# A change to a kernel

A Trainium2 kernel in raw Bass. Each change is traced through the code before it is run; then its result is given, and at the end why.

## The inputs

From the reference program:

~~~python
kernel_name = 'mk_metaformer_d1_conv_nchw384_r2_755444'
~~~

The reference program's inputs, by name, type and shape:

~~~text
x: float32 [16, 192, 32, 32]
L0_conv_weight: float32 [192, 1, 7, 7]
L0_ffn_W1: float32 [768, 192]
L0_ffn_b1: float32 [768]
L0_ffn_W2: float32 [192, 768]
L0_ffn_b2: float32 [192]
~~~

## The kernel

This version passes the check below. Parts that the changes do not touch are left out, as marked.

~~~python
import concourse.bass as bass
from concourse import mybir
from contextlib import ExitStack
F32 = mybir.dt.float32
F16 = mybir.dt.float16
ALU = mybir.AluOpType
ACT = mybir.ActivationFunctionType
AX = mybir.AxisListType
RMAX = bass.bass_isa.ReduceOp.max
P = 128
B, C, H, W = 16, 192, 32, 32
PIX = H * W
HID = 4 * C
KS, PAD = 7, 3
GROUPS = 5
C1 = C - P
HALF = PIX // 2
QTR = HALF // 2
RB = 4
NB = H // RB
NN = B * NB
PAIRS = B // 2
SG = 16
NSG = C // SG
BLK = NN * SG
CG = 4
NCG = C // CG
UW = 64
NQ = 3 * RB
WW = CG * NQ * W
KW = CG // 2 * KS * W
KP = 8
XSC = 16.0
QB, QEPS = 128.0, 1e-5
CLIP = 127.99999237060547
MT = HID // P
RP1 = HID // GROUPS // 3
RP2 = C // GROUPS
FT = (B // GROUPS * GROUPS) * 2
GT = FT // GROUPS
OW = HALF + QTR
WTN = (3 * HID + MT * C) // 2 + C
PREP = 15
ARENA = 52544
YR, Y2R = 9, 8
YC = 3
KEPT = 4
LAGA = GT
LAGH = LAGA + 1
LAG2 = LAGH + 1
LAGE = LAG2 + 1
LAGF = LAGE + GT
MF = 1
VBLK = {k: (0, 1, 2, 3, 8, 9, 10) if k < PAIRS - 2 else tuple(range(9)) for k in range(PAIRS)}
BATCH = ((0, 2), (2, 6), (6, 10), (10, 12), (12, 15))
BSTEP = (-2, -1, 0, 1, 2)
FREED = {3: 2, 4: 3, 5: 3, 6: 4, 7: 5, 8: 5}
THIRD, FOURTH = 5, 26
BUFS = [(0, 1, 0, 1, 0, 2)[u] if u <= THIRD else (1, 0, 2)[u % 3] if u < FOURTH else (3, 2, 1, 0)[(u - FOURTH) % 4]
        for u in range(NCG)]
ROOM = {THIRD: 3, FOURTH: 23}
def build(nc, x, cw, w1, b1, w2, b2, out):
    ctx = ExitStack()
    with ctx:
        arena = ctx.enter_context(nc.sbuf_tensor("arena", [P, ARENA], F32))
        def view(at, words, dt=F32):
            v = arena[:, at:at + words]
            return v if dt == F32 else v.bitcast(dt)
        def sb(name, shape, dt=F32):
            return ctx.enter_context(nc.sbuf_tensor(name, shape, dt))
        def sem(name):
            return ctx.enter_context(nc.semaphore(name))
        kz_d = nc.dram_tensor("kz_d", (NCG, W, CG * KS * W), F32).ap()
        park_d = nc.dram_tensor("park_d", (2 * (B - KEPT), P, RB * C), F32).ap()
        X1 = view(0, NN * C).rearrange("p (n c) -> p n c", n=NN)
        XB = NN * C
        XN = view(XB, C * NN).rearrange("p (c n) -> p c n", c=C)
        R = XB + C * NN
        PW = 3 * PIX
        nat = [view(at, PW).rearrange("p (s n) -> p s n", s=3) for at in (XB - 2 * NB * C, R)]
        KX = view(2 * 2 * NB * C, W * KW)[0:2 * NCG].rearrange("p (w s a u) -> p w s a u", w=W, s=CG // 2, a=KS)
# ... lines 82 to 84 left out
        WF = [view(at, WW) for at in wb_at]
        WB = [w.rearrange("p (c d m) -> p d c m", d=3, c=CG) for w in WF]
        at = XB + WW
        WT = view(at, WTN)
        W1A, W1M, W1Q = [WT[:, i * HID // 2:(i + 1) * HID // 2].bitcast(F16) for i in range(3)]
        W2T = WT[:, 3 * HID // 2:WTN - C].bitcast(F16).rearrange("p (m c) -> p m c", m=MT)
        W2F = WT[:, WTN - C:WTN]
        at += WTN
        w1w = view(at, GROUPS * 3 * C).rearrange("p (g n) -> p g n", g=GROUPS)
        at += GROUPS * 3 * C
# ... lines 95 to 98 left out
        TT = view(XB, 2 * 3 * HALF // 2, F16).rearrange("p (r k n) -> p r k n", r=2, k=3)
        assert 3 * HALF <= WW
        at = XB + WW + WTN
        TN = view(at, 2 * RB * C).rearrange("p (r j c) -> p r j c", r=2, j=RB)
# ... lines 103 to 107 left out
        XL = [view(at + i * C * RB, C * RB).rearrange("p (n c) -> p n c", n=RB) for i in range(3)]
        at += 3 * C * RB
        XF = [view(at + i * C * RB, C * RB).rearrange("p (n c) -> p n c", n=RB) for i in range(2)]
        at += 2 * C * RB
        HI = view(at, (MT - MF) * HALF, F16).rearrange("p (r m n) -> p r m n", r=2, m=MT - MF)
        SA = view(at, NN * 6).rearrange("p (n k) -> p n k", n=NN)
        assert at + NN * 6 <= XB + 8 * BLK and at >= XB + 4 * BLK
        at += (MT - MF) * HALF
        YB = at
        at = ARENA - P - P // 2
        assert YB + YC * MT * HALF <= at and R + PW <= at and R + 2 * WW <= at
        ones, ident = view(at, P), view(at + P, P // 2, F16)
        KK = 2 * KS * KS
        kraw, kacc = [view(7 * 2 * NB * C - (2 - k) * KK, KK)[0:2 * NCG].rearrange("p (s a b) -> p s a b", s=CG // 2, a=KS)
                      for k in range(2)]
        identf = sb("identf", [P, P])
# ... lines 124 to 126 left out
        ST = sb("ST", [P, 2 * NB, 6])
        DF = sb("DF", [P, 2 * NB])
        SM = sb("SM", [P, NN])
        VR = sb("VR", [P, NN])
        wsum = sb("wsum", [P, 2 * GROUPS])
        wmean = sb("wmean", [P, 2 * GROUPS])
        am = sb("am", [P, GT])
        am2 = sb("am2", [P, GT])
        gm = sb("gm", [P, 10])
        bank = [ctx.enter_context(nc.psum_tensor(f"bank{i}", [P, 512], F32)) for i in range(8)]
        cps = bank[0:4]
        t1a = bank[4][:, 0:480].bitcast(F16)
        t1b = bank[5][:, 0:480].bitcast(F16)
        t2 = [bank[2 + m // 3][:, (m % 3) * 96:(m % 3) * 96 + 95].bitcast(F16).rearrange("p (g q) -> p g q", g=GROUPS)
              for m in range(MT)]
        m1p = bank[0:2]
        m2a, m2b = bank[2], bank[3]
        tA, tB = bank[4], bank[5]
        xA, xB = bank[6], bank[7]
        consts = sem("consts"); zeroed = sem("zeroed"); ld_k = sem("ld_k"); ker_step = sem("ker_step")
        st_ker = [sem(f"st_ker{i}") for i in range(W // KP)]
        ld_x = [sem(f"ld_x{i}") for i in range(2)]
        tr1 = sem("tr1"); ev_x = sem("ev_x")
# ... lines 150 to 158 left out
        tnv = sem("tnv"); trP = sem("trP"); trQ = sem("trQ"); thi = sem("thi"); tlo = sem("tlo")
        mm1 = sem("mm1"); ev1 = sem("ev1"); amx = sem("amx")
        gmx = sem("gmx"); gall = sem("gall"); gsc_t = sem("gsc_t"); gsc = sem("gsc")
        gelu = sem("gelu"); hi2 = sem("hi2"); lo2 = sem("lo2")
        mm2 = [sem("mm2a"), sem("mm2b")]; ev2 = sem("ev2"); amx2 = sem("amx2")
        gmx2 = sem("gmx2"); gall2 = sem("gall2"); gsc2_t = sem("gsc2_t"); gsc2 = sem("gsc2")
        xps = sem("xps"); fin = sem("fin"); f15 = sem("f15")
        st_o = [sem(f"st_o{i}") for i in range(Y2R)]; st_f15 = sem("st_f15")
        block = ctx.enter_context(nc.Block())
        def x1half(h, parked):
            return X1[:, RB * h:RB * h + RB, :] if parked is None or h < 2 * KEPT else parked
        def yslot(u):
            r = u % YR
            at = YB + r * MT * HALF if r < YC else KEPT * NB * C + (r - YC) * MT * HALF
            return view(at, MT * HALF).rearrange("p (g n) -> p g n", n=QTR)
        def low_half(u, m0, m1):
            y = yslot(u)[:, 2 * m0:2 * m1, :].bitcast(F16)
            return y.rearrange("p g (n e) -> p g n e", e=2)[:, :, :, 0]
        def hib(u, m0, m1):
            return HI[:, u % 2, m0 - MF:m1 - MF, :].rearrange("p m (h n) -> p (m h) n", n=QTR)
        def conv_out_parts(g):
            return X1[:, :, g * CG:(g + 1) * CG], cps[g % 4][:, :].rearrange("p (c n) -> p n c", c=CG)
        def uses(u):
            return BUFS[:u + 1].count(BUFS[u])
        def user_before(u):
            return max((k for k in range(u) if BUFS[k] == BUFS[u]), default=-1)
        def mean1(k):
            return SM[:, 2 * NB * (k % 3):2 * NB * (k % 3 + 1)]
        def var1(k):
            return VR[:, 2 * NB * (k % 3):2 * NB * (k % 3 + 1)]
        KER_STEPS = 8 + W + 1
        def unit_pieces(k):
            return [i for i in range(W // KP) if i * KP * KW < (k - 1) * 2 * NB * C and (i + 1) * KP * KW > (k - 2) * 2 * NB * C]
        def batch_of(i):
            return next(k for k, (a, z) in enumerate(BATCH) if a <= i < z)
        def taken(i):
            return batch_of(i) + 1
        def load_bands(q, u, rows):
            q.wait_ge(blank, 1 if u < THIRD else 2 if u < FOURTH else 3)
            if user_before(u) >= 0:
                q.wait_ge(conv, user_before(u) + 1)
            for r in rows:
                dst = WF[BUFS[u]][r * W:(r + 1) * W].rearrange("p (c q) -> p c q", c=CG)
                q.dma_start(dst[:, :, (r + 1) * W:(r + 1 + KS) * W], kz_d[u].rearrange("w (c q) -> w c q", c=CG)) \
                    .then_inc(ld_wb[BUFS[u]], 16)
# ... lines 204 to 208 left out
            def load_x(k):
                t = nat[k % 2]
                sp.dma_start(t[:, 0:2, :], x[2 * k:2 * k + 2, 0:P, :].rearrange("b c n -> c b n")).then_inc(ld_x[k % 2], 16)
                for e in range(2):
                    sp.dma_start(t[e * C1:(e + 1) * C1, 2, :], x[2 * k + e, P:C, :]).then_inc(ld_x[k % 2], 16)
# ... lines 214 to 234 left out
            def bring_on(h):
                sp.dma_start(XL[h % 3].rearrange("p n c -> p (n c)"), park_d[h - 2 * KEPT]).then_inc(ld_l[h % 3], 16)
            def bring_back(h):
                sp.dma_start(XF[h % 2].rearrange("p n c -> p (n c)"), park_d[h - 2 * KEPT]).then_inc(ld_f[h % 2], 16)
            def store(u, slot, done):
                b, half = u // 2, u % 2
                sp.dma_start(out[b, 0:P, half * HALF:(half + 1) * HALF], Y2[:, slot, 0:HALF]).then_inc(done, 16)
                for e in range(2):
                    at = half * HALF + e * QTR
                    sp.dma_start(out[b, P:C, at:at + QTR], Y2[e * C1:(e + 1) * C1, slot, HALF:OW]).then_inc(done, 16)
# ... lines 245 to 269 left out
        def _(pool):
            def diagonal(m):
                pool.affine_select(out=m, in_=m, compare_op=ALU.not_equal, fill=1.0, base=0,
                                   pattern=[[-1, P]], channel_multiplier=1).then_inc(consts, 1)
            pool.memset(identf[:, :], 0.0).then_inc(consts, 1)
            pool.wait_ge(consts, 1)
            diagonal(identf[:, :])
            pool.memset(eps[:, 0:1], 1e-6).then_inc(consts, 1)
            pool.memset(eps[:, 1:2], 1e-5 / (XSC * XSC)).then_inc(consts, 1)
            pool.memset(KX[:, W // 2:], 0.0).then_inc(zeroed, 1)
            pool.memset(ident, 0.0).then_inc(consts, 1)
            pool.wait_ge(consts, 5)
            diagonal(ident)
            pool.memset(ones, 1.0).then_inc(consts, 1)
            pool.wait_ge(tr1, NB * PAIRS)
            pool.memset(view(R, 2 * WW), 0.0).then_inc(blank, 1)
            pool.wait_ge(conv, ROOM[THIRD])
            pool.memset(WF[2], 0.0).then_inc(blank, 1)
            pool.wait_ge(conv, ROOM[FOURTH])
            pool.memset(WF[3], 0.0).then_inc(blank, 1)
            for s in range(FT + LAGF):
                if 1 <= s <= FT and s % GT == 0:
                    g = s // GT - 1
                    pool.wait_ge(gmx, g + 1)
                    pool.partition_all_reduce(gm[:, 1:2], gm[:, 0:1], P, RMAX).then_inc(gall, 1)
                u = s - LAGE
                if 0 <= u < FT and u % GT == GT - 1:
                    pool.wait_ge(gmx2, u // GT + 1)
                    pool.partition_all_reduce(gm[:, 7:8], gm[:, 6:7], P, RMAX).then_inc(gall2, 1)
        @block.scalar
        def _(act):
            act.dma_start(b1s[:, :], b1.rearrange("(m p) -> p m", p=P), allow_slow_non_contiguous=True).then_inc(ld_b, 16)
            act.dma_start(b2s[:, 0:1], b2[0:P].rearrange("(p o) -> p o", o=1)).then_inc(ld_b, 16)
            for e in range(2):
                act.dma_start(b2s[e * C1:(e + 1) * C1, 1:2], b2[P:C].rearrange("(p o) -> p o", o=1)).then_inc(ld_b, 16)
            act.wait_ge(consts, 4)
            def bring(k):
# ... lines 307 to 319 left out
            def deviation(k):
                act.wait_ge(var, k + 1)
                v = var1(k)
                act.activation(v, v, ACT.Sqrt, bias=eps[:, 0:1], scale=1.0 / C).then_inc(sd, 1)
            def normal1(k):
                act.wait_ge(nm, k + 1)
                for n in range(2 * NB):
                    if n not in VBLK[k]:
                        b = 2 * NB * k + n
                        last = act.activation(XN[:, :, b], X1[:, b, :], ACT.Identity, bias=mean1(k)[:, n:n + 1],
                                              scale=var1(k)[:, n:n + 1])
                last.then_inc(xnA, 1)
# ... lines 332 to 338 left out
            def sign(dst, src, mean):
                act.activation(dst, src, ACT.Sign, bias=mean, scale=1.0).then_inc(prep_sign, 1)
# ... lines 341 to 358 left out
            def x_alone(h):
                act.wait_ge(xps, h + 1)
                act.activation(Y2[:, Y2R - 2 + h, 0:HALF], xA[:, :], ACT.Copy).then_inc(f15, 1)
                act.activation(Y2[:, Y2R - 2 + h, HALF:OW], xB[:, 0:QTR], ACT.Copy).then_inc(f15, 1)
            def deviation2(k):
                a, z = BATCH[k]
                cols = slice(a * NB, z * NB)
                act.wait_ge(var, PAIRS + k + 1)
                act.activation(VR[:, cols], VR[:, cols], ACT.Sqrt, bias=eps[:, 1:2],
                               scale=1.0 / (C * XSC * XSC)).then_inc(sd, 1)
            def token_high(h):
                if h >= 2:
                    act.wait_ge(mm1, MT * (h - 1))
                act.wait_ge(trP, h + 1)
                act.activation(TT[:, h % 2, 0, :], tA[:, :], ACT.Copy).then_inc(thi, 1)
                act.wait_ge(trQ, h + 1)
                act.activation(TT[:, h % 2, 1, :], tB[:, :], ACT.Copy).then_inc(thi, 1)
            def hidden(s, m):
                c = s * MT + m
                act.wait_ge(mm1, c + 1)
                if m == 0:
                    if s >= YR:
                        act.wait_ge(mm2[1], s - YR + 1)
                    elif s >= YC:
                        act.wait_ge(st_pk[KEPT // 2 + s - YC], 16)
                        act.wait_ge(f15, 4)
                        act.wait_ge(var, PAIRS + FREED[s])
                act.activation(yslot(s)[:, 2 * m:2 * m + 2, :], m1p[c % 2][:, :].rearrange("p (h n) -> p h n", h=2),
                               ACT.Identity, bias=b1s[:, m:m + 1], scale=1.0).then_inc(ev1, 1)
            def gelus(u, part):
                act.wait_ge(gsc, u // GT + 1)
                y = yslot(u)[:, 4 * part:4 * part + 4, :]
                act.activation(y, y, ACT.Gelu, scale=gm[:, 5:6]).then_inc(gelu, 1)
            def high(u, part):
                if part == 0 and u >= 2:
                    act.wait_ge(mm2[1], u - 1)
                act.wait_ge(gelu, 3 * u + part + 1)
                m0, m1 = max(MF, 2 * part), 2 * part + 2
                act.activation(hib(u, m0, m1), yslot(u)[:, 2 * m0:2 * m1, :], ACT.Copy).then_inc(hi2, 1)
            def result(u, part):
                if part == 0:
                    if u >= Y2R:
                        act.wait_ge(st_o[u % Y2R], 48 * (u // Y2R))
                    elif u >= Y2R - 2:
                        act.wait_ge(st_f15, 48 * (u - Y2R + 3))
                    act.wait_ge(mm2[0], u + 1)
                    act.activation(Y2[:, u % Y2R, 0:HALF], m2a[:, :], ACT.Identity, bias=b2s[:, 0:1], scale=1.0).then_inc(ev2, 1)
                else:
                    act.wait_ge(mm2[1], u + 1)
                    act.activation(Y2[:, u % Y2R, HALF:OW], m2b[:, 0:QTR], ACT.Identity, bias=b2s[:, 1:2], scale=1.0) \
                        .then_inc(ev2, 1)
            for s in range(-2, FT + LAGF):
                if s == -2:
                    x_alone(0)
                    x_alone(1)
                if s == -2:
                    deviation2(0)
                u, k, w = s - LAGA, s - LAGH, s - LAGE
                if 0 <= w < FT:
                    result(w, 0)
                for m in range(MT):
                    if 0 <= s < FT:
                        hidden(s, m)
                    if m in (0, 1, 3) and 0 <= k < FT:
                        high(k, min(m, 2))
                    if m == 0 and 0 <= w < FT:
                        result(w, 1)
                    if m == 2 and 0 <= s + 1 < FT:
                        token_high(s + 1)
                    if m >= 4 and 0 <= u < FT:
                        gelus(u, m - 4)
                    for b in range(1, len(BATCH)):
                        if BSTEP[b] + 1 == s and m == 3:
                            deviation2(b)
                if 0 <= u < FT:
                    gelus(u, 2)
        @block.vector
        def _(dve):
            v = nc.vector
            dve.wait_ge(ld_k, 32)
            rev = slice(None, None, -1)
            def rot(s, k):
                w = kraw[:, s, :, :]
                if k == 1:
                    return w[:, :, rev].rearrange("p a b -> p b a")
                if k == 2:
                    return w[:, rev, rev]
                return w[:, rev, :].rearrange("p a b -> p b a")
            n = 0
            for k in (1, 2, 3):
                for s in range(2):
                    v.tensor_tensor(out=kacc[:, s, :, :], in0=(kraw if k == 1 else kacc)[:, s, :, :], in1=rot(s, k),
                                    op=ALU.add).then_inc(ker_step, 1)
                n += 2
                dve.wait_ge(ker_step, n)
# ... lines 454 to 463 left out
            MIX = 15
            def have(kk):
                k = max(0, kk - PAIRS)
                return min(kk, PAIRS) * 2 * NB + sum(q - p for p, q in BATCH[:k]) * NB
# ... lines 468 to 477 left out
            def stats1(k):
                if k >= 3:
                    dve.wait_ge(xnA, k - 2)
                    dve.wait_ge(xnV, k - 2)
                for j in range(NB):
                    dve.wait_ge(ev_x, NB * k + j + 1)
                    for n in (j, j + NB):
                        v.bn_stats(ST[:, n, :], X1[:, 2 * NB * k + n, :]).then_inc(bn, 1)
                merge(k, ST[:, 0:2 * NB, :], DF[:, 0:2 * NB], mean1(k), var1(k))
            def normal1(k):
                mul, add = var1(k), mean1(k)
                dve.wait_ge(sd, k + 1)
                v.reciprocal(mul, mul).then_inc(rs, 1)
                dve.wait_ge(rs, k + 1)
                v.tensor_tensor(out=add, in0=add, in1=mul, op=ALU.mult).then_inc(nm, 1)
                dve.wait_ge(nm, k + 1)
                for n in VBLK[k]:
                    b = 2 * NB * k + n
                    last = v.tensor_scalar(XN[:, :, b], X1[:, b, :], mul[:, n:n + 1], add[:, n:n + 1], ALU.mult, ALU.add)
                last.then_inc(xnV, 1)
# ... lines 498 to 502 left out
            def weight_sums(q):
                dve.wait_ge(ld_w, 32 * GROUPS)
                v.reduce_sum(wsum[0:RP1, q:q + 1], w1w[0:RP1, q, :], axis=AX.X).then_inc(prep_sum, 1)
                v.reduce_sum(wsum[0:RP2, GROUPS + q:GROUPS + q + 1], w2w[0:RP2, q, :], axis=AX.X).then_inc(prep_sum, 1)
            def weight_means():
                dve.wait_ge(prep_tot, 1)
                v.tensor_scalar(wmean[:, 0:GROUPS], bank[4][:, 0:GROUPS], -1.0 / (3 * RP1 * C), None, ALU.mult) \
                    .then_inc(prep_mean, 1)
                v.tensor_scalar(wmean[:, GROUPS:], bank[4][:, GROUPS:2 * GROUPS], -1.0 / (RP2 * HID), None, ALU.mult) \
                    .then_inc(prep_mean, 1)
                dve.wait_ge(ld_b, 64)
                v.tensor_scalar(b1s[:, :], b1s[:, :], XSC, None, ALU.mult).then_inc(bias_step, 1)
            def weight_copies(part):
                dve.wait_ge(prep_t, part + 1)
                n = GROUPS * 3 * RP1
                if part == 0:
                    for dst in (W1A, W1M, W1Q):
                        v.memset(dst[:, n:], 0.0).then_inc(prep_done, 1)
                    for dst, src, ch in ((W1A, t1a, slice(0, P)), (W1Q, t1b, slice(0, P)), (W1M, t1a, slice(0, C1)),
                                         (W1M, t1b, slice(C1, P))):
                        o = dst[ch, 0:n].rearrange("p (g q r) -> p g r q", g=GROUPS, r=3)
                        i = src[ch, :].rearrange("p (g r q) -> p g r q", g=GROUPS, r=3)[:, :, :, 0:RP1]
                        v.tensor_copy(o, i).then_inc(prep_done, 1)
                else:
                    v.memset(W2T[:, :, GROUPS * RP2:], 0.0).then_inc(prep_done, 1)
                    v.memset(W2F[:, GROUPS * RP2:], 0.0).then_inc(prep_done, 1)
                    for m in range(MF):
                        v.tensor_copy(W2F[:, 0:GROUPS * RP2].rearrange("p (g q) -> p g q", g=GROUPS),
                                      t2[m]).then_inc(prep_done, 1)
                    for m in range(MF, MT):
                        v.tensor_copy(W2T[:, m, 0:GROUPS * RP2].rearrange("p (g q) -> p g q", g=GROUPS),
                                      t2[m]).then_inc(prep_done, 1)
            def lower_statistics(a, z):
                for n in range(a, z):
                    v.bn_stats(SA[:, n, :], X1[:, n, 0:P]).then_inc(bnA, 1)
            per = NN // 16
            for g in range(NCG):
                dve.wait_ge(conv, g + 1)
                dst, src = conv_out_parts(g)
                v.tensor_tensor(out=dst, in0=src, in1=dst, op=ALU.add).then_inc(cev, 1)
                if g == 32:
                    dve.wait_ge(cev, P // CG)
# ... lines 545 to 589 left out
            def scales(k):
                a, z = BATCH[k]
                cols = slice(a * NB, z * NB)
                dve.wait_ge(sd, PAIRS + k + 1)
                v.reciprocal(VR[:, cols], VR[:, cols]).then_inc(rs, 1)
                dve.wait_ge(rs, PAIRS + k + 1)
                v.tensor_tensor(out=SM[:, cols], in0=SM[:, cols], in1=VR[:, cols], op=ALU.mult).then_inc(nm, 1)
            def normal(h):
                i, half = h // 2, h % 2
                dve.wait_ge(nm, PAIRS + taken(i))
                if i >= KEPT:
                    dve.wait_ge(ld_l[h % 3], 16 * ((h - 2 * KEPT) // 3 + 1))
                if h >= 2:
                    dve.wait_ge(trQ, h - 1)
                x1 = x1half(h, XL[h % 3])
                for jj in range(RB):
                    n = RB * h + jj
                    last = v.tensor_scalar(TN[:, h % 2, jj, :], x1[:, jj, :], VR[:, n:n + 1], SM[:, n:n + 1], ALU.mult, ALU.add)
                last.then_inc(tnv, 1)
            def token_low(h):
                t = TT[:, h % 2, :, :]
                dve.wait_ge(thi, 2 * h + 2)
                v.tensor_tensor(out=t[:, 2, :], in0=tB[:, :], in1=t[:, 1, :], op=ALU.subtract).then_inc(tlo, 1)
                dve.wait_ge(tlo, 2 * h + 1)
                v.tensor_tensor(out=t[0:C1, 1, :], in0=tA[0:C1, :], in1=t[0:C1, 0, :], op=ALU.subtract).then_inc(tlo, 1)
            def low(u, part):
                dve.wait_ge(hi2, 3 * u + (2 if part == 0 else 3))
                m0, m1 = (MF, MT // 2) if part == 0 else (MT // 2, MT)
                v.tensor_tensor(out=low_half(u, m0, m1), in0=yslot(u)[:, 2 * m0:2 * m1, :], in1=hib(u, m0, m1),
                                op=ALU.subtract).then_inc(lo2, 1)
            def largest(u):
                dve.wait_ge(ev1, MT * (u + 1))
                v.tensor_reduce(am[:, u % GT:u % GT + 1], yslot(u), AX.XY, ALU.max, apply_absolute_value=True).then_inc(amx, 1)
                if u % GT == GT - 1:
                    g = u // GT + 1
                    dve.wait_ge(amx, u + 1)
                    v.tensor_reduce(gm[:, 0:1], am[:, :], AX.X, ALU.max).then_inc(gmx, 1)
                    dve.wait_ge(gall, g)
                    v.tensor_scalar(gm[:, 2:3], gm[:, 1:2], 1.0 / XSC, QEPS, ALU.mult, ALU.add).then_inc(gsc_t, 1)
                    v.reciprocal(gm[:, 3:4], gm[:, 1:2]).then_inc(gsc_t, 1)
                    dve.wait_ge(gsc_t, 4 * g - 2)
                    v.reciprocal(gm[:, 2:3], gm[:, 2:3]).then_inc(gsc_t, 1)
                    dve.wait_ge(gsc_t, 4 * g - 1)
                    v.tensor_scalar(gm[:, 4:5], gm[:, 2:3], QB / XSC, None, ALU.mult).then_inc(gsc_t, 1)
                    dve.wait_ge(gsc_t, 4 * g)
                    if g >= 2:
                        dve.wait_ge(gelu, 3 * GT * (g - 1))
                    v.tensor_scalar(gm[:, 5:6], gm[:, 3:4], CLIP, gm[:, 4:5], ALU.mult, ALU.min).then_inc(gsc, 1)
            def largest2(u):
                dve.wait_ge(ev2, 2 * (u + 1))
                v.tensor_reduce(am2[:, u % GT:u % GT + 1], Y2[:, u % Y2R, :], AX.X, ALU.max,
                                apply_absolute_value=True).then_inc(amx2, 1)
                if u % GT == GT - 1:
                    dve.wait_ge(amx2, u + 1)
                    v.tensor_reduce(gm[:, 6:7], am2[:, :], AX.X, ALU.max).then_inc(gmx2, 1)
            def final(u):
                if u % GT == 0:
                    g = u // GT + 1
                    dve.wait_ge(gall2, g)
                    v.tensor_scalar(gm[:, 8:9], gm[:, 7:8], QEPS, None, ALU.add).then_inc(gsc2_t, 1)
                    v.reciprocal(gm[:, 2:3], gm[:, 7:8]).then_inc(gsc2_t, 1)
                    dve.wait_ge(gsc2_t, 4 * g - 3)
                    v.reciprocal(gm[:, 8:9], gm[:, 8:9]).then_inc(gsc2_t, 1)
                    dve.wait_ge(gsc2_t, 4 * g - 1)
                    v.tensor_scalar(gm[:, 8:9], gm[:, 8:9], QB, None, ALU.mult).then_inc(gsc2_t, 1)
                    dve.wait_ge(gsc2_t, 4 * g)
                    v.tensor_scalar(gm[:, 9:10], gm[:, 2:3], CLIP, gm[:, 8:9], ALU.mult, ALU.min).then_inc(gsc2, 1)
                    dve.wait_ge(gsc2, g)
                y = Y2[:, u % Y2R, :]
                dve.wait_ge(xps, 2 + u + 1)
                v.scalar_tensor_tensor(out=y[:, 0:HALF], in0=y[:, 0:HALF], scalar=gm[:, 9:10], in1=xA[:, :], op0=ALU.mult, op1=ALU.add)
                v.scalar_tensor_tensor(out=y[:, HALF:OW], in0=y[:, HALF:OW], scalar=gm[:, 9:10], in1=xB[:, 0:QTR],
                                       op0=ALU.mult, op1=ALU.add).then_inc(fin, 1)
            dve.wait_ge(cev, NCG)
            for s in range(-2, FT + LAGF):
                for k in range(1, len(BATCH)):
                    if BSTEP[k] + 2 == s:
                        scales(k)
                first = s % GT == 0
                if first and 1 <= s <= FT:
                    largest(s - 1)
                if 0 <= s - LAGF < FT:
                    final(s - LAGF)
                if not first and 1 <= s <= FT:
                    largest(s - 1)
                if 0 <= s - LAGH < FT:
                    low(s - LAGH, 0)
                if 0 <= s + 1 < FT:
                    token_low(s + 1)
                if s >= -1 and s + 2 < FT:
                    normal(s + 2)
                for k in range(len(BATCH)):
                    if BSTEP[k] == s:
# ... lines 683 to 685 left out
                    normal(0)
                if s == -1:
                    weight_copies(1)
                if 0 <= s - LAGH < FT:
                    low(s - LAGH, 1)
                if 0 <= s - LAGE < FT:
                    largest2(s - LAGE)
        @block.tensor
        def _(pe):
            t = nc.tensor
            pe.wait_ge(consts, 2)
            for k in range(PAIRS):
                pe.wait_ge(ld_x[k % 2], 48 * (k // 2 + 1))
                for j in range(NB):
                    n = NB * k + j
                    if n >= 8:
                        pe.wait_ge(ev_x, n - 7)
                    o = bank[n % 8][:, 0:2 * C].rearrange("p (b c) -> p b c", b=2)
                    cols = slice(j * P, (j + 1) * P)
                    for b in range(2):
                        t.transpose(o[:, b, 0:P], nat[k % 2][:, b, cols], identf[:, :])
                    t.transpose(o[:, :, P:C], nat[k % 2][:, 2, cols], identf[:, :]).then_inc(tr1, 1)
            pe.wait_ge(xnA, PAIRS)
            pe.wait_ge(xnV, PAIRS)
            pe.wait_ge(ev_x, NB * PAIRS)
# ... lines 711 to 738 left out
            def x_back(h, parked):
                x1 = x1half(h, parked)
                for jj in range(RB):
                    t.transpose(xA[:, jj * P:(jj + 1) * P], x1[:, jj, 0:P], identf[:, :])
                for jj in range(2):
                    t.transpose(xB[:, jj * P:(jj + 1) * P], x1[:, 2 + jj, C1:C], identf[:, :])
                for jj in range(2):
                    last = t.transpose(xB[0:C1, jj * P:(jj + 1) * P], x1[:, jj, P:C], identf[:, :])
                last.then_inc(xps, 1)
            def tokens(h):
                pe.wait_ge(tnv, h + 1)
                if h >= 1:
                    pe.wait_ge(tlo, 2 * h)
                for jj in range(RB):
                    last = t.transpose(tA[:, jj * P:(jj + 1) * P], TN[:, h % 2, jj, 0:P], identf[:, :])
                last.then_inc(trP, 1)
                for jj in range(RB):
                    last = t.transpose(tB[:, jj * P:(jj + 1) * P], TN[:, h % 2, jj, C1:C], identf[:, :])
                last.then_inc(trQ, 1)
            def hidden(s, m):
                c = s * MT + m
                if m == 0:
                    pe.wait_ge(tlo, 2 * s + 2)
                if c >= 2:
                    pe.wait_ge(ev1, c - 1)
                o = m1p[c % 2][:, :]
                fs = slice(m * P, (m + 1) * P)
                t.matmul(o, W1A[:, fs], TT[:, s % 2, 0, :], start=True, stop=False)
                t.matmul(o, W1M[:, fs], TT[:, s % 2, 1, :], start=False, stop=False)
                t.matmul(o, W1Q[:, fs], TT[:, s % 2, 2, :], start=False, stop=True).then_inc(mm1, 1)
            def products(u, m):
                if m < MF:
                    return ((W2F, yslot(u)[:, 2 * m:2 * m + 2, :]),)
                return ((W2T[:, m, :], hib(u, m, m + 1)), (W2T[:, m, :], low_half(u, m, m + 1)))
            def lower(u, m):
                if m == 0:
                    pe.wait_ge(gelu, 3 * u + 1)
                    if u >= 1:
                        pe.wait_ge(ev2, 2 * u - 1)
                if m == MF:
                    pe.wait_ge(lo2, 2 * u + 1)
                if m == MT // 2:
                    pe.wait_ge(lo2, 2 * u + 2)
                o = m2a[:, :].rearrange("p (h n) -> p h n", h=2)
                for n, (wt, src) in enumerate(products(u, m)):
                    last = t.matmul(o, wt[:, 0:P], src, start=(m == n == 0), stop=(m == MT - 1 and n == 1))
                if m == MT - 1:
                    last.then_inc(mm2[0], 1)
            def upper(u):
                if u >= 1:
                    pe.wait_ge(ev2, 2 * u)
                for m in range(MT):
                    for n, (wt, src) in enumerate(products(u, m)):
                        for e in range(2):
                            last = t.matmul(m2b[e * C1:(e + 1) * C1, 0:QTR], wt[:, P:C], src[:, e, :],
                                            start=(m == n == 0), stop=(m == MT - 1 and n == 1))
                last.then_inc(mm2[1], 1)
            pe.wait_ge(cev, NCG)
            for s in range(-2, FT + LAGF):
                if s == -2:
                    pe.wait_ge(prep_sign, 2 * GROUPS)
                    for m in range(MT):
                        for q in range(GROUPS):
                            last = t.transpose(t2[m][:, q, :], w2s[q][0:RP2, m, :], ident[0:RP2, 0:RP2])
                    last.then_inc(prep_t, 1)
                    for half in range(2):
                        if half:
                            pe.wait_ge(f15, 2)
                        x_back(FT + half, None)
                    continue
# ... lines 809 to 811 left out
                if s == 0:
                    pe.wait_ge(prep_done, PREP)
                    pe.wait_ge(bias_step, 1)
                for m in range(MT):
                    if 0 <= s < FT:
                        hidden(s, m)
                    if 0 <= u < FT:
                        lower(u, m)
                    if m == 1 and 0 <= s < FT - 1:
                        tokens(s + 1)
                    if m == 3 and 0 <= v < FT:
                        pe.wait_ge(f15, 4)
                        if v:
                            pe.wait_ge(fin, v)
                        if v >= 2 * KEPT:
                            pe.wait_ge(ld_f[v % 2], 16 * ((v - 2 * KEPT) // 2 + 1))
                        x_back(v, XF[v % 2])
                if 0 <= u < FT:
                    upper(u)
def kernel(x, L0_conv_weight, L0_ffn_W1, L0_ffn_b1, L0_ffn_W2, L0_ffn_b2):
# ... lines 832 to 836 left out
    for name, a in (("x", np.asarray(x).reshape(B, C, PIX)), ("cw", L0_conv_weight), ("w1", L0_ffn_W1),
# ... lines 838 to 840 left out
        args.append(nc.dram_tensor(name, a.shape, mybir.dt.from_np(a.dtype), kind="ExternalInput").ap())
    out = nc.dram_tensor("out", (B, C, PIX), F32, kind="ExternalOutput").ap()
# ... lines 843 to 846 left out
~~~

## The check

Each version is built for the chip and then run in the instruction-level simulator with its race detector on. The run must end, and the outputs must be finite and agree with the reference within bounds. A version can fail by a data race, a semaphore race, a deadlock, NaN or inf, wrong values, a read of memory that it has not written, or a refusal by the build. The simulator fills memory that was never written with NaN and refuses most reads of bytes that still belong to an earlier tile. The race detector takes semaphore waits and drains, with what follows from them, as order. Queue order serves between TensorE's matmuls and transposes, except in the row-tile case below; on another engine it does not order a compute instruction's write after an earlier compute instruction's read, whatever the distance. It also counts as data races, when nothing orders them, two engines on one PSUM bank and 32-partition quadrant, reads included; two matmuls from different row tiles of one tiling mode into one bank and quadrant; and two Pool instructions in which different Q7 cores both read or both write the same 16 partitions, the cores being counted from each operand's start partition. A wait on an engine's compute instruction covers its earlier compute instructions. Most reads of SBUF or PSUM bytes last written under another tensor's name are refused, padding included.

## Change 1, to the kernel above

~~~diff
--- before.py
+++ after.py
@@ -6,7 +6,6 @@
 ALU = mybir.AluOpType
 ACT = mybir.ActivationFunctionType
 AX = mybir.AxisListType
-RMAX = bass.bass_isa.ReduceOp.max
 P = 128
 B, C, H, W = 16, 192, 32, 32
 PIX = H * W
@@ -39,9 +38,9 @@
 FT = (B // GROUPS * GROUPS) * 2
 GT = FT // GROUPS
 OW = HALF + QTR
-WTN = (3 * HID + MT * C) // 2 + C
-PREP = 15
-ARENA = 52544
+WTN = (3 * HID + MT * C) // 2
+PREP = 14
+ARENA = 52480
 YR, Y2R = 9, 8
 YC = 3
 KEPT = 4
@@ -50,7 +49,6 @@
 LAG2 = LAGH + 1
 LAGE = LAG2 + 1
 LAGF = LAGE + GT
-MF = 1
 VBLK = {k: (0, 1, 2, 3, 8, 9, 10) if k < PAIRS - 2 else tuple(range(9)) for k in range(PAIRS)}
 BATCH = ((0, 2), (2, 6), (6, 10), (10, 12), (12, 15))
 BSTEP = (-2, -1, 0, 1, 2)
@@ -87,8 +85,7 @@
         at = XB + WW
         WT = view(at, WTN)
         W1A, W1M, W1Q = [WT[:, i * HID // 2:(i + 1) * HID // 2].bitcast(F16) for i in range(3)]
-        W2T = WT[:, 3 * HID // 2:WTN - C].bitcast(F16).rearrange("p (m c) -> p m c", m=MT)
-        W2F = WT[:, WTN - C:WTN]
+        W2T = WT[:, 3 * HID // 2:WTN].bitcast(F16).rearrange("p (m c) -> p m c", m=MT)
         at += WTN
         w1w = view(at, GROUPS * 3 * C).rearrange("p (g n) -> p g n", g=GROUPS)
         at += GROUPS * 3 * C
@@ -109,10 +106,10 @@
         at += 3 * C * RB
         XF = [view(at + i * C * RB, C * RB).rearrange("p (n c) -> p n c", n=RB) for i in range(2)]
         at += 2 * C * RB
-        HI = view(at, (MT - MF) * HALF, F16).rearrange("p (r m n) -> p r m n", r=2, m=MT - MF)
+        HI = view(at, MT * HALF, F16).rearrange("p (r m n) -> p r m n", r=2, m=MT)
         SA = view(at, NN * 6).rearrange("p (n k) -> p n k", n=NN)
         assert at + NN * 6 <= XB + 8 * BLK and at >= XB + 4 * BLK
-        at += (MT - MF) * HALF
+        at += MT * HALF
         YB = at
         at = ARENA - P - P // 2
         assert YB + YC * MT * HALF <= at and R + PW <= at and R + 2 * WW <= at
@@ -133,6 +130,7 @@
         am = sb("am", [P, GT])
         am2 = sb("am2", [P, GT])
         gm = sb("gm", [P, 10])
+        gs = sb("gs", [P, 2])
         bank = [ctx.enter_context(nc.psum_tensor(f"bank{i}", [P, 512], F32)) for i in range(8)]
         cps = bank[0:4]
         t1a = bank[4][:, 0:480].bitcast(F16)
@@ -143,6 +141,8 @@
         m2a, m2b = bank[2], bank[3]
         tA, tB = bank[4], bank[5]
         xA, xB = bank[6], bank[7]
+        row = [bank[b][0:1, QTR:QTR + P] for b in (3, 7)]
+        top = [bank[b][:, QTR + P:QTR + P + 1] for b in (3, 7)]
         consts = sem("consts"); zeroed = sem("zeroed"); ld_k = sem("ld_k"); ker_step = sem("ker_step")
         st_ker = [sem(f"st_ker{i}") for i in range(W // KP)]
         ld_x = [sem(f"ld_x{i}") for i in range(2)]
@@ -159,9 +159,9 @@
         tnv = sem("tnv"); trP = sem("trP"); trQ = sem("trQ"); thi = sem("thi"); tlo = sem("tlo")
         mm1 = sem("mm1"); ev1 = sem("ev1"); amx = sem("amx")
         gmx = sem("gmx"); gall = sem("gall"); gsc_t = sem("gsc_t"); gsc = sem("gsc")
-        gelu = sem("gelu"); hi2 = sem("hi2"); lo2 = sem("lo2")
+        gelu = sem("gelu"); hiA = sem("hiA"); hiV = sem("hiV"); lo2 = sem("lo2")
         mm2 = [sem("mm2a"), sem("mm2b")]; ev2 = sem("ev2"); amx2 = sem("amx2")
-        gmx2 = sem("gmx2"); gall2 = sem("gall2"); gsc2_t = sem("gsc2_t"); gsc2 = sem("gsc2")
+        gmx2 = sem("gmx2"); gtr = [sem(f"gtr{i}") for i in range(2)]; gone = [sem(f"gone{i}") for i in range(2)]; gall2 = sem("gall2"); gsc2_t = sem("gsc2_t"); gsc2 = sem("gsc2")
         xps = sem("xps"); fin = sem("fin"); f15 = sem("f15")
         st_o = [sem(f"st_o{i}") for i in range(Y2R)]; st_f15 = sem("st_f15")
         block = ctx.enter_context(nc.Block())
@@ -175,7 +175,7 @@
             y = yslot(u)[:, 2 * m0:2 * m1, :].bitcast(F16)
             return y.rearrange("p g (n e) -> p g n e", e=2)[:, :, :, 0]
         def hib(u, m0, m1):
-            return HI[:, u % 2, m0 - MF:m1 - MF, :].rearrange("p m (h n) -> p (m h) n", n=QTR)
+            return HI[:, u % 2, m0:m1, :].rearrange("p m (h n) -> p (m h) n", n=QTR)
         def conv_out_parts(g):
             return X1[:, :, g * CG:(g + 1) * CG], cps[g % 4][:, :].rearrange("p (c n) -> p n c", c=CG)
         def uses(u):
@@ -287,15 +287,18 @@
             pool.memset(WF[2], 0.0).then_inc(blank, 1)
             pool.wait_ge(conv, ROOM[FOURTH])
             pool.memset(WF[3], 0.0).then_inc(blank, 1)
+            half = MT // 2
+            def low(u, m0, done):
+                pool.wait_ge(done, u + 1)
+                for m in range(m0, m0 + half):
+                    last = pool.tensor_tensor(out=low_half(u, m, m + 1), in0=yslot(u)[:, 2 * m:2 * m + 2, :],
+                                              in1=hib(u, m, m + 1), op=ALU.subtract)
+                last.then_inc(lo2, 1)
             for s in range(FT + LAGF):
-                if 1 <= s <= FT and s % GT == 0:
-                    g = s // GT - 1
-                    pool.wait_ge(gmx, g + 1)
-                    pool.partition_all_reduce(gm[:, 1:2], gm[:, 0:1], P, RMAX).then_inc(gall, 1)
-                u = s - LAGE
-                if 0 <= u < FT and u % GT == GT - 1:
-                    pool.wait_ge(gmx2, u // GT + 1)
-                    pool.partition_all_reduce(gm[:, 7:8], gm[:, 6:7], P, RMAX).then_inc(gall2, 1)
+                if 0 <= s - LAGH < FT:
+                    low(s - LAGH, half, hiV)
+                if 0 <= s - LAGH < FT:
+                    low(s - LAGH, 0, hiA)
         @block.scalar
         def _(act):
             act.dma_start(b1s[:, :], b1.rearrange("(m p) -> p m", p=P), allow_slow_non_contiguous=True).then_inc(ld_b, 16)
@@ -389,12 +392,13 @@
                 act.wait_ge(gsc, u // GT + 1)
                 y = yslot(u)[:, 4 * part:4 * part + 4, :]
                 act.activation(y, y, ACT.Gelu, scale=gm[:, 5:6]).then_inc(gelu, 1)
-            def high(u, part):
-                if part == 0 and u >= 2:
+            def high(u, m0, m1):
+                act.wait_ge(gelu, 3 * (u + 1))
+                if u >= 2:
                     act.wait_ge(mm2[1], u - 1)
-                act.wait_ge(gelu, 3 * u + part + 1)
-                m0, m1 = max(MF, 2 * part), 2 * part + 2
-                act.activation(hib(u, m0, m1), yslot(u)[:, 2 * m0:2 * m1, :], ACT.Copy).then_inc(hi2, 1)
+                last = act.activation(hib(u, m0, m1), yslot(u)[:, 2 * m0:2 * m1, :], ACT.Copy)
+                if m1 == MT // 2:
+                    last.then_inc(hiA, 1)
             def result(u, part):
                 if part == 0:
                     if u >= Y2R:
@@ -413,25 +417,26 @@
                     x_alone(1)
                 if s == -2:
                     deviation2(0)
-                u, k, w = s - LAGA, s - LAGH, s - LAGE
+                u, k, w, first = s - LAGA, s - LAGH, s - LAGE, s % GT == 0
                 if 0 <= w < FT:
                     result(w, 0)
                 for m in range(MT):
                     if 0 <= s < FT:
                         hidden(s, m)
-                    if m in (0, 1, 3) and 0 <= k < FT:
-                        high(k, min(m, 2))
+                    if m < 2 and 0 <= k < FT:
+                        high(k, 2 * m, m + 2)
                     if m == 0 and 0 <= w < FT:
                         result(w, 1)
                     if m == 2 and 0 <= s + 1 < FT:
                         token_high(s + 1)
-                    if m >= 4 and 0 <= u < FT:
-                        gelus(u, m - 4)
+                    if m >= 3 and 0 <= u < FT and not first:
+                        gelus(u, m - 3)
                     for b in range(1, len(BATCH)):
                         if BSTEP[b] + 1 == s and m == 3:
                             deviation2(b)
-                if 0 <= u < FT:
-                    gelus(u, 2)
+                if 0 <= u < FT and first:
+                    for part in range(3):
+                        gelus(u, part)
         @block.vector
         def _(dve):
             v = nc.vector
@@ -525,11 +530,7 @@
                         v.tensor_copy(o, i).then_inc(prep_done, 1)
                 else:
                     v.memset(W2T[:, :, GROUPS * RP2:], 0.0).then_inc(prep_done, 1)
-                    v.memset(W2F[:, GROUPS * RP2:], 0.0).then_inc(prep_done, 1)
-                    for m in range(MF):
-                        v.tensor_copy(W2F[:, 0:GROUPS * RP2].rearrange("p (g q) -> p g q", g=GROUPS),
-                                      t2[m]).then_inc(prep_done, 1)
-                    for m in range(MF, MT):
+                    for m in range(MT):
                         v.tensor_copy(W2T[:, m, 0:GROUPS * RP2].rearrange("p (g q) -> p g q", g=GROUPS),
                                       t2[m]).then_inc(prep_done, 1)
             def lower_statistics(a, z):
@@ -612,29 +613,32 @@
                 v.tensor_tensor(out=t[:, 2, :], in0=tB[:, :], in1=t[:, 1, :], op=ALU.subtract).then_inc(tlo, 1)
                 dve.wait_ge(tlo, 2 * h + 1)
                 v.tensor_tensor(out=t[0:C1, 1, :], in0=tA[0:C1, :], in1=t[0:C1, 0, :], op=ALU.subtract).then_inc(tlo, 1)
-            def low(u, part):
-                dve.wait_ge(hi2, 3 * u + (2 if part == 0 else 3))
-                m0, m1 = (MF, MT // 2) if part == 0 else (MT // 2, MT)
-                v.tensor_tensor(out=low_half(u, m0, m1), in0=yslot(u)[:, 2 * m0:2 * m1, :], in1=hib(u, m0, m1),
-                                op=ALU.subtract).then_inc(lo2, 1)
+            def high(u):
+                dve.wait_ge(gelu, 3 * (u + 1))
+                if u >= 2:
+                    dve.wait_ge(mm2[1], u - 1)
+                v.tensor_copy(hib(u, MT // 2, MT), yslot(u)[:, MT:2 * MT, :]).then_inc(hiV, 1)
             def largest(u):
                 dve.wait_ge(ev1, MT * (u + 1))
                 v.tensor_reduce(am[:, u % GT:u % GT + 1], yslot(u), AX.XY, ALU.max, apply_absolute_value=True).then_inc(amx, 1)
                 if u % GT == GT - 1:
-                    g = u // GT + 1
                     dve.wait_ge(amx, u + 1)
                     v.tensor_reduce(gm[:, 0:1], am[:, :], AX.X, ALU.max).then_inc(gmx, 1)
-                    dve.wait_ge(gall, g)
-                    v.tensor_scalar(gm[:, 2:3], gm[:, 1:2], 1.0 / XSC, QEPS, ALU.mult, ALU.add).then_inc(gsc_t, 1)
-                    v.reciprocal(gm[:, 3:4], gm[:, 1:2]).then_inc(gsc_t, 1)
-                    dve.wait_ge(gsc_t, 4 * g - 2)
-                    v.reciprocal(gm[:, 2:3], gm[:, 2:3]).then_inc(gsc_t, 1)
-                    dve.wait_ge(gsc_t, 4 * g - 1)
-                    v.tensor_scalar(gm[:, 4:5], gm[:, 2:3], QB / XSC, None, ALU.mult).then_inc(gsc_t, 1)
-                    dve.wait_ge(gsc_t, 4 * g)
-                    if g >= 2:
-                        dve.wait_ge(gelu, 3 * GT * (g - 1))
-                    v.tensor_scalar(gm[:, 5:6], gm[:, 3:4], CLIP, gm[:, 4:5], ALU.mult, ALU.min).then_inc(gsc, 1)
+            def over_row(k, g):
+                dve.wait_ge(gtr[k], g)
+                v.tensor_reduce(gs[0:1, k:k + 1], row[k], AX.X, ALU.max).then_inc(gone[k], 1)
+            def scale(g):
+                dve.wait_ge(gall, g)
+                v.tensor_scalar(gm[:, 2:3], top[0], 1.0 / XSC, QEPS, ALU.mult, ALU.add).then_inc(gsc_t, 1)
+                v.reciprocal(gm[:, 3:4], top[0]).then_inc(gsc_t, 1)
+                dve.wait_ge(gsc_t, 4 * g - 2)
+                v.reciprocal(gm[:, 2:3], gm[:, 2:3]).then_inc(gsc_t, 1)
+                dve.wait_ge(gsc_t, 4 * g - 1)
+                v.tensor_scalar(gm[:, 4:5], gm[:, 2:3], QB / XSC, None, ALU.mult).then_inc(gsc_t, 1)
+                dve.wait_ge(gsc_t, 4 * g)
+                if g >= 2:
+                    dve.wait_ge(gelu, 3 * GT * (g - 1))
+                v.tensor_scalar(gm[:, 5:6], gm[:, 3:4], CLIP, gm[:, 4:5], ALU.mult, ALU.min).then_inc(gsc, 1)
             def largest2(u):
                 dve.wait_ge(ev2, 2 * (u + 1))
                 v.tensor_reduce(am2[:, u % GT:u % GT + 1], Y2[:, u % Y2R, :], AX.X, ALU.max,
@@ -642,19 +646,18 @@
                 if u % GT == GT - 1:
                     dve.wait_ge(amx2, u + 1)
                     v.tensor_reduce(gm[:, 6:7], am2[:, :], AX.X, ALU.max).then_inc(gmx2, 1)
+            def scale2(g):
+                dve.wait_ge(gall2, g)
+                v.tensor_scalar(gm[:, 8:9], top[1], QEPS, None, ALU.add).then_inc(gsc2_t, 1)
+                v.reciprocal(gm[:, 7:8], top[1]).then_inc(gsc2_t, 1)
+                dve.wait_ge(gsc2_t, 4 * g - 3)
+                v.reciprocal(gm[:, 8:9], gm[:, 8:9]).then_inc(gsc2_t, 1)
+                dve.wait_ge(gsc2_t, 4 * g - 1)
+                v.tensor_scalar(gm[:, 8:9], gm[:, 8:9], QB, None, ALU.mult).then_inc(gsc2_t, 1)
+                dve.wait_ge(gsc2_t, 4 * g)
+                v.tensor_scalar(gm[:, 9:10], gm[:, 7:8], CLIP, gm[:, 8:9], ALU.mult, ALU.min).then_inc(gsc2, 1)
+                dve.wait_ge(gsc2, g)
             def final(u):
-                if u % GT == 0:
-                    g = u // GT + 1
-                    dve.wait_ge(gall2, g)
-                    v.tensor_scalar(gm[:, 8:9], gm[:, 7:8], QEPS, None, ALU.add).then_inc(gsc2_t, 1)
-                    v.reciprocal(gm[:, 2:3], gm[:, 7:8]).then_inc(gsc2_t, 1)
-                    dve.wait_ge(gsc2_t, 4 * g - 3)
-                    v.reciprocal(gm[:, 8:9], gm[:, 8:9]).then_inc(gsc2_t, 1)
-                    dve.wait_ge(gsc2_t, 4 * g - 1)
-                    v.tensor_scalar(gm[:, 8:9], gm[:, 8:9], QB, None, ALU.mult).then_inc(gsc2_t, 1)
-                    dve.wait_ge(gsc2_t, 4 * g)
-                    v.tensor_scalar(gm[:, 9:10], gm[:, 2:3], CLIP, gm[:, 8:9], ALU.mult, ALU.min).then_inc(gsc2, 1)
-                    dve.wait_ge(gsc2, g)
                 y = Y2[:, u % Y2R, :]
                 dve.wait_ge(xps, 2 + u + 1)
                 v.scalar_tensor_tensor(out=y[:, 0:HALF], in0=y[:, 0:HALF], scalar=gm[:, 9:10], in1=xA[:, :], op0=ALU.mult, op1=ALU.add)
@@ -665,18 +668,32 @@
                 for k in range(1, len(BATCH)):
                     if BSTEP[k] + 2 == s:
                         scales(k)
-                first = s % GT == 0
-                if first and 1 <= s <= FT:
+                g, g2 = s // GT, (s - LAGF) // GT + 1
+                first, first2 = s % GT == 0 and 1 <= g <= FT // GT, (s - LAGF) % GT == 0 and 0 <= s - LAGF < FT
+                if first:
+                    if 0 <= s - LAGH < FT:
+                        high(s - LAGH)
                     largest(s - 1)
-                if 0 <= s - LAGF < FT:
+                if s > 5 and s + 2 < FT:
+                    normal(s + 2)
+                if not first and 0 <= s - LAGH < FT:
+                    high(s - LAGH)
+                if first:
+                    over_row(0, g)
+                if first2:
+                    over_row(1, g2)
+                elif 0 <= s - LAGF < FT:
                     final(s - LAGF)
-                if not first and 1 <= s <= FT:
+                if first:
+                    scale(g)
+                elif 1 <= s <= FT:
                     largest(s - 1)
-                if 0 <= s - LAGH < FT:
-                    low(s - LAGH, 0)
+                if first2:
+                    scale2(g2)
+                    final(s - LAGF)
                 if 0 <= s + 1 < FT:
                     token_low(s + 1)
-                if s >= -1 and s + 2 < FT:
+                if -1 <= s <= 5:
                     normal(s + 2)
                 for k in range(len(BATCH)):
                     if BSTEP[k] == s:
@@ -686,8 +703,6 @@
                     normal(0)
                 if s == -1:
                     weight_copies(1)
-                if 0 <= s - LAGH < FT:
-                    low(s - LAGH, 1)
                 if 0 <= s - LAGE < FT:
                     largest2(s - LAGE)
         @block.tensor
@@ -766,31 +781,31 @@
                 t.matmul(o, W1A[:, fs], TT[:, s % 2, 0, :], start=True, stop=False)
                 t.matmul(o, W1M[:, fs], TT[:, s % 2, 1, :], start=False, stop=False)
                 t.matmul(o, W1Q[:, fs], TT[:, s % 2, 2, :], start=False, stop=True).then_inc(mm1, 1)
+            def as_row(k, largest, g):
+                pe.wait_ge(largest, g)
+                t.transpose(row[k], gm[:, 6 * k:6 * k + 1], identf[:, :]).then_inc(gtr[k], 1)
+            def to_all(k, done, g):
+                pe.wait_ge(gone[k], g)
+                t.matmul(top[k], ones[0:1, :], gs[0:1, k:k + 1], start=True, stop=True).then_inc(done, 1)
             def products(u, m):
-                if m < MF:
-                    return ((W2F, yslot(u)[:, 2 * m:2 * m + 2, :]),)
-                return ((W2T[:, m, :], hib(u, m, m + 1)), (W2T[:, m, :], low_half(u, m, m + 1)))
+                return hib(u, m, m + 1), low_half(u, m, m + 1)
             def lower(u, m):
                 if m == 0:
-                    pe.wait_ge(gelu, 3 * u + 1)
+                    pe.wait_ge(lo2, 2 * u + 2)
                     if u >= 1:
                         pe.wait_ge(ev2, 2 * u - 1)
-                if m == MF:
-                    pe.wait_ge(lo2, 2 * u + 1)
-                if m == MT // 2:
-                    pe.wait_ge(lo2, 2 * u + 2)
                 o = m2a[:, :].rearrange("p (h n) -> p h n", h=2)
-                for n, (wt, src) in enumerate(products(u, m)):
-                    last = t.matmul(o, wt[:, 0:P], src, start=(m == n == 0), stop=(m == MT - 1 and n == 1))
+                for n, src in enumerate(products(u, m)):
+                    last = t.matmul(o, W2T[:, m, 0:P], src, start=(m == n == 0), stop=(m == MT - 1 and n == 1))
                 if m == MT - 1:
                     last.then_inc(mm2[0], 1)
             def upper(u):
                 if u >= 1:
                     pe.wait_ge(ev2, 2 * u)
                 for m in range(MT):
-                    for n, (wt, src) in enumerate(products(u, m)):
+                    for n, src in enumerate(products(u, m)):
                         for e in range(2):
-                            last = t.matmul(m2b[e * C1:(e + 1) * C1, 0:QTR], wt[:, P:C], src[:, e, :],
+                            last = t.matmul(m2b[e * C1:(e + 1) * C1, 0:QTR], W2T[:, m, P:C], src[:, e, :],
                                             start=(m == n == 0), stop=(m == MT - 1 and n == 1))
                 last.then_inc(mm2[1], 1)
             pe.wait_ge(cev, NCG)
@@ -812,6 +827,8 @@
                 if s == 0:
                     pe.wait_ge(prep_done, PREP)
                     pe.wait_ge(bias_step, 1)
+                g, g2 = s // GT, (s - LAGF) // GT + 1
+                first, first2 = s % GT == 0 and 1 <= g <= FT // GT, (s - LAGF) % GT == 0 and 0 <= s - LAGF < FT
                 for m in range(MT):
                     if 0 <= s < FT:
                         hidden(s, m)
@@ -819,7 +836,15 @@
                         lower(u, m)
                     if m == 1 and 0 <= s < FT - 1:
                         tokens(s + 1)
-                    if m == 3 and 0 <= v < FT:
+                    if first and m == 2:
+                        as_row(0, gmx, g)
+                    if first and m == 3:
+                        to_all(0, gall, g)
+                    if first2 and m == 0:
+                        as_row(1, gmx2, g2)
+                    if first2 and m == 1:
+                        to_all(1, gall2, g2)
+                    if m == 4 and 0 <= v < FT:
                         pe.wait_ge(f15, 4)
                         if v:
                             pe.wait_ge(fin, v)
~~~

### Trace

1. Hunks in order.
- Constants: `RMAX` and `MF` go, `WTN` becomes 1728, `PREP` 14, `ARENA` 52480.
- `W2F` goes and `HI` grows to MT·HALF words.
- `gs` [128,2] is new.
- `row` and `top` are new PSUM views: `bank[3]` and `bank[7]`, columns 256:384 of partition 0, and column 384 of all partitions.
- Semaphores `hiA`, `hiV`, `gtr[2]`, `gone[2]` replace `hi2`.
- Pool: the two `partition_all_reduce` calls are replaced by `low`.
- ACT: `high` now covers m 0..2 in two calls, and the gelus are moved.
- DVE: `high(u)`, `over_row`, `scale` and `scale2` appear, and `normal` moves earlier for s > 5.
- PE: `as_row` and `to_all` appear, `products` and `lower` change, and x_back moves to m == 4.

2. Numbers: FT=30, GT=6, LAGA=6, LAGH=7, LAG2=8, LAGE=9, LAGF=15. `first` holds at s=6,12,18,24,30 and `first2` at s=15,21,27,33,39, so they never coincide. PE's `u`, `v` are set in left-out lines; `LAG2` (8) and `LAGF` (15) are the lags that fit, since ACT's `result(w, …)` uses w=s-9, one step after `upper`.

3. Space. XB=24576 and R=49152. `R + PW` = 52224 and `R + 2 * WW` = 52224, against at=52480-192=52288, so both asserts hold. YB moves by -192+512=+320 and its limit by -64. Part of the sum between is left out; with only Y2 at 8 slots there (6144 words) YB+9216 is 51648, so it appears to fit. The tensors outside the arena gain 8 bytes and the arena loses 256. No refusal is visible here.

4. `PREP`. Part 0 gives 3 memsets and 4 copies, 7 in all. Part 1 gives one memset and 6 copies, also 7. The total of 14 matches.

5. Operand legality. Pool's `low` uses only SBUF (`yslot`, `hib`, `low_half`), so the ban on PSUM is kept. `to_all` multiplies `ones[0:1, :]` by `gs[0:1, k:k+1]`, both fp32 and K=1, into [128,1]. `as_row` transposes [128,1] into [1,128]. `gs` row 0 is written by `over_row` and awaited by `gone`. DVE reads of `row` and `top` each take one PSUM input. All legal.

6. Deadlock? At s=12 PE reaches m=2 needing ev1≥73 and `gmx`≥2. DVE's `high(5)` needs gelu≥18, which ACT issued in step 11, and `largest(11)` needs ev1≥72, also step 11. `over_row(0,2)` then waits for gtr[0], `to_all` at m=3 waits for gone[0], and `scale` waits for `gall`. ACT's gelus of a first step come after its loop over m, so hidden(12,·) is not held up by `gsc`. `lower(4,0)` needs lo2≥10, given by Pool in its step 11 from hiV≥5 and hiA≥5. At s=15, `as_row(1)` needs `gmx2`≥1 from `largest2(5)` in DVE step 14. No cycle shows.

7. Do the small transposes break an accumulation group in bank 3? The Trainium skill says a `first_mm` write clears bits over the bank and quadrants written, not data. When `as_row(0, …)` runs, `lower` is accumulating in bank 2, while `upper` ran whole at the end of the previous step. No group in bank 3 is open, so the sums are safe.

8. Is `as_row(0, …)` ordered against ACT's read of bank 3? ACT reads `m2b[:, 0:QTR]` in `result(w, 1)`, all four quadrants; PE writes `bank[3][0:1, 256:384]`, quadrant 0. The columns differ, but the PSUM page of the Trainium skill says to guard by bank and quadrant, since disjoint columns collide too.
- s=6: w=-3 and there is no result, so it is clean.
- s=12: w=3. ACT's order is `result(3, 0)` (ev2=7), `hidden(12,0)` (ev1=73), `high(5,0,2)`, `result(3, 1)` (ev2=8), `hidden(12,1)` (ev1=74).
- PE in step 12 before `as_row(0, gmx, 2)`: `hidden(12,2)` has c=74 and waits `ev1, c - 1` = 73; `lower(4,0)` waits `ev2, 2 * u - 1` = 7 and lo2≥10; `tokens(13)` waits tnv≥14 and tlo≥26; `as_row` waits gmx≥2.

9. Each wait's reach. ev1=73 is `hidden(12,0)`, ahead of `result(3, 1)` on ACT, so it says nothing of that read. ev2≥7 covers only part 0. lo2≥10 goes back to ACT's `high(4, …)` in step 11. tlo≥26 goes back to `token_high(12)`, step 11. gmx≥2 goes back through `largest(11)` to ev1=72 and through `high(5)` to gelu=18, both step 11; DVE's last `largest2` was unit 2, ev2≥6. None reaches ev2=8. A wait that would cover it, ev2≥2u=8, stands in `upper(4)`, after the loop over m. Thus the PE write and the ACT read of bank 3, quadrant 0, are unordered.

10. `over_row(0,2)` on DVE reads `row[0]` in bank 3 after gtr[0]=2, and that chain has the same gap against `result(3, 1)`. A second engine pair is therefore unordered.

11. Are the reads of `top[0]` in `scale(2)` finished before `upper(4)` writes bank 3 at the end of PE step 12? After `to_all`, PE waits ev1≥75 and 76 and ev2≥8. ACT's instructions behind these (`hidden(12,2)`, `hidden(12,3)`, `token_high(13)`) wait on PE and on earlier units, not on `gsc_t` or `gsc`. `scale` signals only `gsc_t` and `gsc`, which PE never awaits. DVE reads against PE writes in bank 3 are unordered as well. At g=1 the gap closes: `upper(0)` follows lo2≥2, which needs hiV≥1 from DVE step 7, after `scale(1)`.

12. Bank 7 at s=15: `scale2(1)` reads `top[1]`, while PE goes on to `x_back(0, …)` at m=4, writing xB. Its printed waits are f15≥4 and, for v>0, fin≥v, which reaches only `final(v-1)` of the step before. ACT's ev1 chain does not involve `scale2`. This is unordered too. `as_row(1, …)` itself is safe: gmx2 follows earlier finals on DVE's queue.

13. Other places. Pool's `low` reads `hib` after hiV or hiA, and the later overwrite of HI waits mm2[1]≥u-1, after PE consumed it behind lo2≥2u+2. Values in the scales keep their formulas, with the maximum now taken by transpose, reduce and broadcast. No wrong-value fault stands out.

14. Forecast: the build should accept the kernel and no hang is seen. The first fault met is at s=12: PE's `as_row(0, gmx, 2)` and ACT's `result(3, 1)` on bank 3, quadrant 0, with no semaphore between. The detector goes by order from waits, so it should report this however the timing falls; the reads of `top` in steps 11 and 12 are further cases. A data race, a PSUM bank conflict, is expected.

Verdict before the run: it fails with a data race (chance of passing: 5 in 100).

### Result

The version failed with a data race.

~~~text
PsumBankConflict: PSUM bank conflict (core 0): PE WRITE(bank3) and the earlier Activation READ(bank3) both use PSUM bank 3, partitions 0-31, and nothing orders them: the earlier instruction is Activation instruction #401 and engine PE is only synchronized with Activation instructions through #399.
Prior Instruction I-1539 : ACT Activation wait:S[mm2b]>=4 out=[dt.float32@arena_set+32192:[[52480, 128], [1, 256]]] in=[dt.float32@bank3_set:[[512, 128], [1, 256]], dt.float32@b2s_set+1:[[2, 128], [1, 1]], 1, 0] func=ActivationFunctionType.Identity  update:S[ev2]++1
Current Instruction I-5611 :  PE Matmult wait:S[gmx]>=2 out=[dt.float32@bank3_set+256:[[512, 1], [1, 128]]] in=[dt.float32@identf_set:[[128, 128], [1, 128]], dt.float32@gm_set:[[10, 128], [1, 1]]] start_tensor_calc=True stop_tensor_calc=True is_transpose=True tile_size=(128, 32) tile_position=(0, 0)  update:S[gtr0]++1
~~~

## Trying a fix

Steps 8 and 9 found it: I-5611 is `as_row(0, gmx, 2)`, I-1539 is `result(3, 1)`, Activation #401, past the covered #399. A repair must also order PE behind the `top` reads of steps 11 and 12, in banks 3 and 7.

~~~diff
--- before.py
+++ after.py
@@ -838,4 +838,6 @@
                         tokens(s + 1)
                     if first and m == 2:
+                        if u >= 1:
+                            pe.wait_ge(ev2, 2 * u)
                         as_row(0, gmx, g)
                     if first and m == 3:
@@ -847,4 +849,6 @@
                     if m == 4 and 0 <= v < FT:
                         pe.wait_ge(f15, 4)
+                        if first2:
+                            pe.wait_ge(gsc2, g2)
                         if v:
                             pe.wait_ge(fin, v)
@@ -853,4 +857,6 @@
                         x_back(v, XF[v % 2])
                 if 0 <= u < FT:
+                    if first:
+                        pe.wait_ge(gsc, g)
                     upper(u)
 def kernel(x, L0_conv_weight, L0_ffn_W1, L0_ffn_b1, L0_ffn_W2, L0_ffn_b2):
~~~

At s=12, `ev2` >= 8 covers `result(3, 1)`, which needs only `upper(3)` of step 11. `gsc` and `gsc2` put the `top` reads before `upper` and `x_back`. The new waits could deadlock, but `final(3)` at s=18 gets its `x_back` before the `gsc` wait, and `scale2` precedes `final` on DVE. Left-out SP queue order, with `normal` moved earlier, remains the main risk; a pass is likely. Chance of passing: 85 in 100.

The patched version passed the check.

The run confirms that no race, hang or wrong value remains in the simulator; the patched version was not run on a chip. The patch cures the fault and keeps the change. "Needs only `upper(3)`" is false: ACT's queue also puts `hidden(12,0)` first. `gsc` waits for the whole `scale`, where `gsc_t` ≥ 4g-2 covers the reads. The `gsc2` wait rests on step 12's guess at `v`, and no run tested it alone.

## Why change 1 failed

The PSUM page of the Trainium skill sets the rule: order two engines by bank and 32-partition quadrant, not by column. Before the change the printed PE code wrote bank 3, from s = 0 on, only in `upper`, whose `ev2` ≥ 2u wait stands ahead of its matmuls; the group maxima went through SBUF on Pool.

A chip would be harmed whenever the two accesses overlap: that page measured a TensorE write with a ScalarE read, disjoint columns included, as `PSUM_COLLISION`, with mostly wrong data in the colliding reads.

The trace in hindsight. The forecast was right; steps 8 and 9 decided it with the exact pair.

Step 2's `v`, among "the lags that fit", rests on left-out lines. A `v` of s-14, one step ahead of `final(s - LAGF)`, fits the printed waits as well, and nothing printed decides between the two.

Step 12 may therefore be false where it says "while PE goes on to `x_back(0, …)`". With a `v` of s-14 it is `x_back(1)` at s=15, which waits for fin≥1, raised by `final(0)` after `scale2(1)` on DVE. The `gsc2` wait would then be redundant, and step 14's "steps 11 and 12" would repeat the slip.

Steps 10 and 11 hold by the code, though no run reported either pair. Step 3's guess on Y2 is borne out in its base: offset 32192 gives 29376, the end of `TN`. That nothing else lies between Y2 and `XL`, which 51648 assumes, is not printed, but the build's asserts passed.

To carry over. When a change puts new PSUM results into spare columns of a bank another engine evacuates, list every reader of that bank and quadrant and check that a wait before the new write reaches the last read, not merely an earlier instruction on that reader's queue. Check as well that the next write to that bank and quadrant from another engine waits for the reads of the new columns.
